# A change to a kernel

A Trainium2 kernel in raw Bass. Each change is traced through the code before it is run; then its result is given, and at the end why.

## The inputs

The reference program's inputs, by name, type and shape:

~~~text
x: float32 [4, 512, 512]
ctx_2048: float32 [4, 512, 512]
mask_Bx1xS2_ff0: float32 [4, 1, 512]
L0_attn_W_in: float32 [512, 1536]
L0_attn_b_in: float32 [1536]
L0_attn_W_out: float32 [512, 512]
L0_attn_b_out: float32 [512]
L0_attn_gamma: float32 [512]
L0_attn_beta: float32 [512]
L0_ffn_W_q: float32 [512, 128]
L0_ffn_keys: float32 [2, 64, 64]
L0_ffn_down_embed: float32 [1024, 512]
L0_ffn_up_embed: float32 [1024, 512]
L0_ffn_gate_w: float32 [512, 2048]
L0_ffn_up_w: float32 [512, 2048]
L0_ffn_down_w: float32 [2048, 512]
~~~

## The kernel

This version passes the check below. Parts that the changes do not touch are left out, as marked.

~~~python
from contextlib import ExitStack
import numpy as np
import concourse.bass as bass
from concourse import mybir
F32 = mybir.dt.float32
F32R = mybir.dt.float32r
BF16 = mybir.dt.bfloat16
I32 = mybir.dt.int32
U32 = mybir.dt.uint32
ALU = mybir.AluOpType
ACT = mybir.ActivationFunctionType
AX = mybir.AxisListType
P = 128
B, S, D = 4, 512, 512
KC = D // P
NT = B * S // P
TB = S // P
# ... lines 18 to 20 left out
GC = GF // P
NG = F // GF
NE, NK, TOPK, DQ = 1024, 64, 8, 64
LN_EPS = 1e-5
# ... lines 25 to 29 left out
UNITS = NG * TB
# ... lines 31 to 53 left out
        self.eng, self.sem, self.base, self.n = eng, sem, 0, 0
    def did(self, instruction):
        instruction.then_inc(self.sem, 1)
        self.n += 1
        return self.n
    def wait(self, n=None):
        self.eng.wait_ge(self.sem, self.base + (self.n if n is None else n))
def decoder_layer(nc, x, ctx, mask, w_in, b_in, w_out, b_out, gamma, beta, w_q, keys, down_embed, up_embed,
# ... lines 62 to 65 left out
    out_tiles = out.rearrange("b s d -> (b s) d").rearrange("(b k p h) d -> b k p (h d)", b=B, k=2, p=P)
# ... lines 67 to 73 left out
    with ExitStack() as whole:
        def sem(name):
            return whole.enter_context(nc.semaphore(name))
        def keep(name, shape, dt):
            return whole.enter_context(nc.sbuf_tensor(name, shape, dt))
        gu = [whole.enter_context(nc.psum_tensor(f"gu{i}", [P, 512], F32)) for i in range(4)]
        ob = [whole.enter_context(nc.psum_tensor(f"ob{i}", [P, 512], F32)) for i in range(4)]
        xall = keep("xall", [P, NT * D], F32)
# ... lines 82 to 84 left out
        neg_half = keep("neg_half", [P, 8], F32)
# ... lines 86 to 90 left out
        mv2 = keep("mv2", [P, TB, 2], F32)
        var2 = keep("var2", [P, TB], F32)
        rstd2 = keep("rstd2", [P, TB], F32)
        amax_x = keep("amax_x", [P, NT], F32)
        amax_c = keep("amax_c", [P, B], F32)
# ... lines 96 to 103 left out
        gate_s = [[w[:, 2 * s, D:3 * D].rearrange("p (c n) -> p c n", c=KC) for w in (w_hi, w_lo)] for s in range(2)]
        up_s = [[w[:, 2 * s + 1, D:3 * D].rearrange("p (c n) -> p c n", c=KC) for w in (w_hi, w_lo)] for s in range(2)]
        down_s = [[w[:, 2 * s:2 * s + GC, 0:D] for w in (w_hi, w_lo)] for s in range(2)]
        w_stage = [xhat[:, 2 * i:2 * i + 2].rearrange("p t n -> p (t n)") for i in range(2)]
        w_in_s = [sem("w_in0"), sem("w_in1")]
        whi_done, wlo_done, xm_in = sem("whi_done"), sem("wlo_done"), [sem(f"xm_in{b}") for b in range(B)]
# ... lines 110 to 120 left out
        with ExitStack() as first:
            def sb(name, shape, dt):
                return first.enter_context(nc.sbuf_tensor(name, shape, dt))
            wo_hi = sb("wo_hi", [P, KC, D], F32R)
            wo_lo = sb("wo_lo", [P, KC, D], F32R)
            stage = [sb(f"stage{i}", [P, KC * D], F32) for i in range(2)]
            xn_hi = sb("xn_hi", [P, KC, S], F32R)
            xn_lo = sb("xn_lo", [P, KC, S], F32R)
            xs = sb("xs", [P, 2, S], F32)
            qT = sb("qT", [P, KC, S], F32)
            y_hi = sb("y_hi", [P, KC, S], F32R)
            y_lo = sb("y_lo", [P, KC, S], F32R)
# ... lines 133 to 145 left out
            wgt = sb("wgt", [P, 2, 1], F32)
            ones_col = sb("ones_col", [P, 1], F32)
# ... lines 148 to 153 stand in the diff
            wq_raw, wo_raw = sem("wq_raw"), sem("wo_raw")
            gb_in, bq_in, bkv_in, hb_in = sem("gb_in"), sem("bq_in"), sem("bkv_in"), sem("hb_in")
            c_in, trig_in = sem("c_in"), sem("trig_in")
            w_hi_done, w_lo_done, wq_hi_done, wq_lo_done, wo_hi_done, wo_lo_done = (
                sem(n) for n in ("w_hi_done", "w_lo_done", "wq_hi_done", "wq_lo_done", "wo_hi_done", "wo_lo_done"))
            half_done = sem("half_done")
            var_ready, rstd_ready = sem("var_ready"), sem("rstd_ready")
            xhat_done, xt_mm, xs_done, hi_done, lo_done = sem("xhat_done"), sem("xt_mm"), sem("xs_done"), sem("hi_done"), sem("lo_done")
            kv_mm, kv_out, sq_done, wgt_ready, prod_done, asum_mm = (sem(n) for n in ("kv_mm", "kv_out", "sq_done", "wgt_ready", "prod_done", "asum_mm"))
            total_in, rsum_done, mix_mm, amul_done = sem("total_in"), sem("rsum_done"), sem("mix_mm"), sem("amul_done")
            qt_mm, qt_out, yhi_done, ylo_done = sem("qt_mm"), sem("qt_out"), sem("yhi_done"), sem("ylo_done")
# ... lines 165 to 171 stand in the diff
            CTX_ORDER = (B - 1, 0, 1, 2)
            def tile(j):
                return xall[:, j * D:(j + 1) * D]
# ... lines 175 to 184 stand in the diff
                    sp.dma_start(xall[:, b * TB * D:(b + 1) * TB * D].rearrange("p (k n) -> p k n", k=2), x_tiles[b]).then_inc(x_in[b], 16)
                def load_ctx(b):
                    sp.dma_start(stage[1][:].rearrange("p (c n) -> p c n", c=KC), ctx_v[:, b]).then_inc(c_in, 16)
                sp.dma_start(xall[:, 0:2 * D], x_tiles[0][:, 0]).then_inc(x_half, 16)
                sp.dma_start(xall[:, 2 * D:4 * D], x_tiles[0][:, 1]).then_inc(x_in[0], 16)
                sp.dma_start(ident[:], consts[:, C_ID:C_ID + P]).then_inc(ident_in, 16)
                for c in range(KC):
                    sp.dma_start(w_stage_of(c), w_in_v[c][:, D:3 * D]).then_inc(w_raw[c], 16)
                sp.dma_start(b_kv[:], b_in[D:3 * D].partition_broadcast(P)).then_inc(bkv_in, 16)
# ... lines 194 to 217 left out
            def _(pool):
# ... lines 219 to 226 left out
                def add_bias(b):
                    pool.wait_ge(xhat_done, TB * (b + 1))
                    if b == 0:
                        pool.wait_ge(half_done, 1)
                    nc.gpsimd.dma_start(xall[:, b * TB * D:(b + 1) * TB * D].rearrange("p (t n) -> p t n", t=TB), half_bo[:].unsqueeze(1).broadcast_to([P, TB, D]),
                                        accum_op=ALU.add).then_inc(xb_in, 16)
# ... lines 233 to 245 left out
                def z_rstd(b):
                    pool.wait_ge(var2_ready, b + 1)
                    if b:
                        pool.wait_ge(x1_done, TB * b)
                    nc.gpsimd.tensor_tensor(rstd2[:], var2[:], neg_half[:, 0:TB], ALU.pow).then_inc(rstd2_ready, 1)
                x_rstd(0)
                for b in range(B):
                    if b >= 2:
                        z_rstd(b - 2)
                    weight(b, 0)
# ... lines 256 to 276 stand in the diff
                    act.dma_start(dst[:], src.rearrange("(c p) -> p c", p=P), allow_slow_non_contiguous=True).then_inc(count, 16)
                act.wait_ge(s_pool_const, 1)
                nc.scalar.activation(warm[:], neg_half[:, 0:1], ACT.Copy)
                def high_w(c):
                    act.wait_ge(w_raw[c], 16)
                    nc.scalar.activation(w_hi[:, c, D:3 * D], w_stage_of(c), ACT.Copy).then_inc(w_hi_done, 1)
# ... lines 283 to 288 left out
                def scaled_x(b, c):
                    j = KC * b + c
                    act.wait_ge(xt_mm, j + 1)
                    if j >= 2:
                        act.wait_ge(lo_done, j - 1)
                    nc.scalar.activation(xs[:, c % 2], ob[c % 2][:], ACT.Identity, scale=gam[:, c:c + 1], bias=bet[:, c:c + 1]).then_inc(xs_done, 1)
                def high_x(b, c):
                    act.wait_ge(xs_done, KC * b + c + 1)
                    if b and c == 0:
                        act.wait_ge(qt_mm, KC * b)
                    nc.scalar.activation(xn_hi[:, c], xs[:, c % 2], ACT.Copy).then_inc(hi_done, 1)
                def high(b, c):
                    scaled_x(b, c)
                    high_x(b, c)
                def squares(b, i):
# ... lines 304 to 316 left out
                def query(b, c):
                    act.wait_ge(qt_mm, KC * b + c + 1)
                    if b:
                        act.wait_ge(ylo_done, KC * (b - 1) + c + 1)
                    elif c == 0:
                        act.wait_ge(wq_lo_done, 1)
                        act.wait_ge(bq_in, 16)
                    nc.scalar.activation(qT[:, c], ob[2 + c % 2][:], ACT.Identity, bias=b_q[:, c:c + 1]).then_inc(qt_out, 1)
                def high_y(b, c):
# ... lines 326 to 336 stand in the diff
                        act.wait_ge(c_amax, B)
                        act.wait_ge(scale_done, 1)
# ... lines 339 to 341 left out
                    nc.scalar.activation(stage[1][:], stage[1][:], ACT.Copy, scale=scale_c[:, 0:1]).then_inc(c_scaled, 1)
                    act.wait_ge(c_scaled, n + 1)
                    nc.scalar.activation(stage[0][:].bitcast(BF16)[:, 0:KC * D], stage[1][:], ACT.Abs, scale=ROUND_TO_4_BITS).then_inc(c_y, 1)
# ... lines 345 to 354 left out
                for b in range(B):
# ... lines 356 to 363 left out
                    squares(b, 2)
                    if b:
# ... lines 366 to 396 stand in the diff
                def x_stats(b, tiles):
                    for i in tiles:
                        own.did(nc.vector.bn_stats(stat6[:, i], tile(b * TB + i)))
                def x_variance(b):
                    own.wait()
                    for i in range(TB):
                        own.did(nc.vector.bn_aggr(mv[:, b * TB + i], stat6[:, i]))
                    own.wait()
# ... lines 405 to 426 left out
                def low(b, c):
                    dve.wait_ge(hi_done, KC * b + c + 1)
                    nc.vector.tensor_tensor(xn_lo[:, c], xs[:, c % 2], xn_hi[:, c].bitcast(F32), ALU.subtract).then_inc(lo_done, 1)
                def ctx_amax(b):
                    dve.wait_ge(c_in, 16 * (b + 1))
                    nc.vector.tensor_reduce(amax_c[:, b:b + 1], stage[1][:], AX.X, ALU.max, apply_absolute_value=True).then_inc(c_amax, 1)
                def ctx_quantise(n):
                    b = CTX_ORDER[n]
                    dve.wait_ge(c_y, n + 1)
                    own.did(nc.vector.scalar_tensor_tensor(stage[1][:], stage[0][:].bitcast(BF16)[:, 0:KC * D], ROUND_SUBNORMAL, stage[1][:], ALU.max, ALU.add))
                    own.wait()
                    nc.vector.scalar_tensor_tensor(ctx_q[:, b * KC * D:(b + 1) * KC * D], stage[0][:].bitcast(BF16)[:, 0:KC * D], ROUND_SUBNORMAL, stage[1][:], ALU.max, ALU.subtract).then_inc(c_quant, 1)
                def largest(amax):
                    nc.vector.tensor_reduce(amax1[:, 0:1], amax, AX.X, ALU.max).then_inc(amax_t, 1)
# ... lines 441 to 460 left out
                def products(b, i):
# ... lines 462 to 472 left out
                    own.did(nc.vector.scalar_tensor_tensor(sinp.rearrange("p (n t) -> p n t", t=2), k_t[:, 0:ROT].rearrange("p (n t) -> p n t", t=2), w_t,
                                                           v_t[:, 0:ROT].rearrange("p (n t) -> p n t", t=2)[:, :, ::-1], ALU.mult, ALU.mult))
                    own.wait()
                    cos2 = trig[:, i, 0].unsqueeze(2).broadcast_to([P, P, 2])
                    sin2 = trig[:, i, 1].unsqueeze(2).broadcast_to([P, P, 2])
                    own.did(nc.vector.tensor_tensor(cosp.rearrange("p (n t) -> p n t", t=2), both[:, 0:ROT].rearrange("p (n t) -> p n t", t=2), cos2, ALU.mult))
                    nc.vector.tensor_tensor(sinp.rearrange("p (n t) -> p n t", t=2), sinp.rearrange("p (n t) -> p n t", t=2), sin2, ALU.mult).then_inc(prod_done, 1)
                def multiplier(b):
# ... lines 481 to 491 stand in the diff
                    dve.wait_ge(xb_in, 16 * (b + 1))
                    nc.vector.scalar_tensor_tensor(tile(j), tile(j), 2.0, att_bank(b, i)[:], ALU.mult, ALU.add).then_inc(z_done, 1)
                    dve.wait_ge(z_done, j + 1)
                    own.did(nc.vector.bn_stats(stat6[:, i], tile(j)))
                def variance(tiles):
                    own.wait()
                    for i in tiles:
                        own.did(nc.vector.bn_aggr(mv2[:, i], stat6[:, i]))
# ... lines 500 to 514 stand in the diff
                x_stats(0, (2, 3))
                x_variance(0)
                normalise(0)
                for c in range(KC):
                    low_w(c)
                    low(0, c)
                dve.wait_ge(bkv_in, 16)
                dve.wait_ge(trig_in, 16)
                for b in range(B):
                    if b >= 2:
                        ctx_quantise(2 * b - 4)
                    add_kv_bias(b, 0)
                    if b == 0:
                        add_kv_bias(b, 1)
                        low_wq()
# ... lines 530 to 547 stand in the diff
                        multiplier(b - 1)
                        for c in range(KC):
# ... lines 550 to 561 stand in the diff
                    products(b, 2)
                    if b == 0:
# ... lines 564 to 614 stand in the diff
                scale_all(scale_x, 1)
                first_steps.append(own.base + own.n)
            @block.tensor
            def _(pe):
                def three(dst, lhs_hi, lhs_lo, rhs_hi, rhs_lo, start, stop):
                    nc.tensor.matmul(dst, lhs_hi, rhs_hi, start=start, stop=False)
                    nc.tensor.matmul(dst, lhs_hi, rhs_lo, start=False, stop=False)
                    return nc.tensor.matmul(dst, lhs_lo, rhs_hi, start=False, stop=stop)
# ... lines 623 to 628 left out
                def transposes(b, c):
# ... lines 630 to 633 left out
                    for i in range(TB):
                        if c == 0:
                            pe.wait_ge(xhat_done, TB * b + i + 1)
                        last = nc.tensor.transpose(ob[c % 2][:, i * P:(i + 1) * P], xhat[:, i, c * P:(c + 1) * P], ident[:])
                    last.then_inc(xt_mm, 1)
                def key_value(b, i, k):
# ... lines 640 to 646 left out
                    cols = slice(i * P, (i + 1) * P)
                    for part, w in ((0, w_hi), (1, w_lo)):
                        for n in range(2):
                            nc.tensor.matmul(gu[2 * (i % 2) + n][:], xn_hi[:, k, cols], w[:, k, (1 + n) * D:(2 + n) * D], start=(k == 0 and part == 0), stop=False)
                    for n in range(2):
                        last = nc.tensor.matmul(gu[2 * (i % 2) + n][:], xn_lo[:, k, cols], w_hi[:, k, (1 + n) * D:(2 + n) * D], start=False, stop=(k == KC - 1))
# ... lines 653 to 664 stand in the diff
                    nc.tensor.matmul(ob[1][:, 0:2], mix[:, 2], rsum[:, 6:8], start=False, stop=False, skip_group_check=True)
                    nc.tensor.matmul(ob[1][:, 2:4], ident[:], rsum[:, 2:4], start=False, stop=True, skip_group_check=True).then_inc(mix_mm, 1)
# ... lines 667 to 672 stand in the diff
                        pe.wait_ge(qt_out, KC * (b - 1) + 3 + c)
                    if b == 0 and c == 0:
                        pe.wait_ge(wq_lo_done, 1)
                    for k in range(KC):
# ... lines 677 to 696 stand in the diff
                transposes(0, 1)
                transposes(0, 2)
# ... lines 699 to 705 left out
                for b in range(B):
                    if b:
# ... lines 708 to 710 left out
                        token_sums(b - 1)
                    for k in range(KC):
                        key_value(b, 2, k)
                    if b:
# ... lines 715 to 720 stand in the diff
                        gather_largest(0)
                    query(b, 1)
                    if b == 1:
                        spread(0)
# ... lines 725 to 749 stand in the diff
                    for c in range(KC):
                        last = nc.tensor.transpose(gu[i][:, c * P:(c + 1) * P], xall[:, i * D + c * P:i * D + (c + 1) * P], ident[:])
                    last.then_inc(x1t_mm, 1)
                for i in range(TB):
                    attention(LAST, i)
                pe.wait_ge(z_done, NT - 3)
                gather_largest(1)
                spread(1)
        with ExitStack() as second:
            def sb(name, shape, dt):
                return second.enter_context(nc.sbuf_tensor(name, shape, dt))
# ... lines 761 to 778 left out
            denom = sb("denom", [P, NT], F32)
# ... lines 780 to 782 left out
            stat6b = sb("stat6b", [P, 2, TB, 6], F32)
# ... lines 784 to 789 stand in the diff
            ctx_f32 = ctx_q[:].bitcast(F32)
            qT = ctx_f32[:, 0:NT * P]
            routing = ctx_f32[:, NT * P:2 * NT * P].rearrange("p (b k s h n) -> p b k s h n", b=B, k=2, s=2, h=2)
# ... lines 793 to 801 left out
            key_in, x2_out, row_in, x2_in = sem("key_in"), [sem(f"x2_out{b}") for b in range(B)], sem("row_in"), [sem("x2_in0"), sem("x2_in1")]
            y_scaled, y_done, q_done, cross_mm, z2_done, v3_ready, r3_ready, x2_done, x2t_mm, h2_done, l2_done = (
                sem(n) for n in ("y_scaled", "y_done", "q_done", "cross_mm", "z2_done", "v3_ready", "r3_ready", "x2_done", "x2t_mm", "h2_done", "l2_done"))
            gate_mm, up_mm, silu_done, mid_done, hhi_done, hlo_done, down_mm, acc_done = (
                sem(n) for n in ("gate_mm", "up_mm", "silu_done", "mid_done", "hhi_done", "hlo_done", "down_mm", "acc_done"))
            query_mm, query_out, route_mm, route_out, soft_in, exp_done = (sem(n) for n in ("query_mm", "query_out", "route_mm", "route_out", "soft_in", "exp_done"))
# ... lines 808 to 813 stand in the diff
            def x1t_bank(b, i):
# ... lines 815 to 817 left out
            PICKS = [(t, k) for t in range(NT) for k in range(TOPK + 1)]
# ... lines 819 to 829 left out
            def _(sp):
# ... lines 831 to 872 left out
                waiting += [(unit_of_dot((TOPK + 1) * (t - 1) - 1), 1, t, 0) for t in range(2, NT)]
                for _, tokens, a, r in sorted(waiting):
                    if tokens:
# ... lines 876 to 887 stand in the diff
                return ap if r == 2 else ap.rearrange("p c n -> p (c n)")
            def stage_of(r, slot):
                if r == 2:
                    return w_stage[slot].rearrange("p (c n) -> p c n", c=GC)
                return w_stage[slot][:, 0:KC * P] if r == 3 else w_stage[slot]
            @block.gpsimd
            def _(pool):
                own = Steps(pool, s_psteps)
                own.base, own.n = 0, TB * B
                def low_w(m, g_set, r, slot):
                    pool.wait_ge(whi_done, m + 1)
                    hi, lo = parts(g_set, r)
                    nc.gpsimd.tensor_tensor(flat(lo, r), stage_of(r, slot), flat(hi, r).bitcast(F32), ALU.subtract).then_inc(wlo_done, 1)
                def low_h(n, c):
                    pool.wait_ge(hhi_done, GC * n + c + 1)
                    hi, lo = h_of(n)
# ... lines 904 to 943 left out
                def final_power(b):
                    pool.wait_ge(var_out, b + 1)
                    nc.gpsimd.tensor_tensor(rstd3[:, b % 2], var3[:, b % 2], neg_half[:, 0:TB], ALU.pow).then_inc(rstd_out, 1)
# ... lines 947 to 950 left out
                for n in range(BODY, UNITS):
# ... lines 952 to 957 left out
                        low_w(m, (n // TB + 1) % 2, n % TB - 1, m % 2)
# ... lines 959 to 965 stand in the diff
                    act.wait_ge(w_in_s[slot], 16 * ((m - slot) // 2 + 1))
# ... lines 967 to 969 left out
                    elif r == 2:
# ... lines 971 to 973 left out
                    hi = parts(g_set, r)[0]
# ... lines 975 to 1050 left out
                for n in range(BODY, UNITS):
# ... lines 1052 to 1057 left out
                    if n % TB and n // TB + 1 < NG:
                        g, r = n // TB + 1, n % TB - 1
# ... lines 1060 to 1065 stand in the diff
                own.base, own.n = 0, first_steps[0]
                def quantise(b, tiles):
                    for i in tiles:
# ... lines 1069 to 1076 left out
                def residual(b, tiles):
                    for i in tiles:
                        j = TB * b + i
                        dve.wait_ge(cross_mm, j + 1)
                        dve.wait_ge(xm_in[b], 16)
                        nc.vector.scalar_tensor_tensor(tile(j), ob[i][:], unscale[:], tile(j), ALU.mult, ALU.add).then_inc(z2_done, 1)
                        dve.wait_ge(z2_done, j + 1)
                        own.did(nc.vector.bn_stats(stat6[:, i], tile(j)))
                def variance(ready):
                    own.wait()
                    for i in range(TB):
                        own.did(nc.vector.bn_aggr(mv2[:, i], stat6[:, i]))
                    own.wait()
                    nc.vector.tensor_scalar(var2[:], mv2[:, :, 1], LN_EPS, None, ALU.add).then_inc(ready, 1)
# ... lines 1091 to 1244 left out
                def add_down(unit, i):
                    dve.wait_ge(down_mm, TB * unit + i + 1)
                    j = TB * (unit % TB) + i
                    nc.vector.tensor_tensor(tile(j), ob[i][:], tile(j), ALU.add).then_inc(acc_done, 1)
                def final_stats(b, i):
                    dve.wait_ge(acc_done, TB * (UNITS - TB + b) + i + 1)
                    own.did(nc.vector.bn_stats(stat6b[:, b % 2, i], tile(TB * b + i)))
                def final_variance(b):
                    own.wait()
                    for i in range(TB):
                        own.did(nc.vector.bn_aggr(mv3[:, b % 2, i], stat6b[:, b % 2, i]))
                    own.wait()
                    if b >= 2:
                        dve.wait_ge(rstd_out, b - 1)
                    nc.vector.tensor_scalar(var3[:, b % 2], mv3[:, b % 2, :, 1], LN_EPS, None, ALU.add).then_inc(var_out, 1)
                def final_normalise(b):
                    dve.wait_ge(rstd_out, b + 1)
                    for i in range(TB):
                        nc.vector.tensor_scalar(tile(TB * b + i), tile(TB * b + i), mv3[:, b % 2, i, 0:1], rstd3[:, b % 2, i:i + 1], ALU.subtract, ALU.mult).then_inc(y_out, 1)
                for n in range(BODY, UNITS):
# ... lines 1265 to 1273 left out
                    for i in range(TB):
                        add_down(n - 1, i)
                        if n > UNITS - TB:
                            final_stats(n - (UNITS - TB) - 1, i)
                    if n > UNITS - TB:
# ... lines 1279 to 1292 stand in the diff
                    nc.tensor.matmul(dst, lhs[0], rhs[0], start=start, stop=False)
                    nc.tensor.matmul(dst, lhs[0], rhs[1], start=False, stop=False)
                    return nc.tensor.matmul(dst, lhs[1], rhs[0], start=False, stop=stop)
                def transposes(b, tiles, bank, count, free, ready=None):
                    for i in tiles:
# ... lines 1298 to 1300 left out
                        for c in range(KC):
                            j = TB * b + i
                            last = nc.tensor.transpose(gu[bank(i)][:, c * P:(c + 1) * P], xall[:, j * D + c * P:j * D + (c + 1) * P], ident[:])
                        last.then_inc(count, 1)
                def cross(b, free):
                    for i in range(TB):
                        free(i)
                        pe.wait_ge(q_done, TB * b + i + 1)
                        for c in range(KC):
                            last = nc.tensor.matmul(ob[i][:], x_q[:, i, c], ctx_q[:, (b * KC + c) * D:(b * KC + c + 1) * D], start=(c == 0), stop=(c == KC - 1))
                        last.then_inc(cross_mm, 1)
                def gate_up(n, g_set, tb, c, w_loads, between=None):
                    cols = slice(tb * S, (tb + 1) * S)
# ... lines 1314 to 1316 left out
                    for k in range(KC):
                        last = three(gu[2 * c][:], [w[:, k, fs] for w in gate_s[g_set]], (x2_hi[:, k, cols], x2_lo[:, k, cols]), k == 0, k == KC - 1)
# ... lines 1319 to 1323 left out
                    for k in range(KC):
                        last = three(gu[2 * c + 1][:], [w[:, k, fs] for w in up_s[g_set]], (x2_hi[:, k, cols], x2_lo[:, k, cols]), k == 0, k == KC - 1)
# ... lines 1326 to 1429 left out
~~~

## The check

Each version is built for the chip and then run in the instruction-level simulator with its race detector on. The run must end, and the outputs must be finite and agree with the reference within bounds. A version can fail by a data race, a semaphore race, a deadlock, NaN or inf, wrong values, a read of memory that it has not written, or a refusal by the build. The simulator fills memory that was never written with NaN and refuses most reads of bytes that still belong to an earlier tile. The race detector takes semaphore waits and drains, with what follows from them, as order. Queue order serves between TensorE's matmuls and transposes, except in the row-tile case below; on another engine it does not order a compute instruction's write after an earlier compute instruction's read, whatever the distance. It also counts as data races, when nothing orders them, two engines on one PSUM bank and 32-partition quadrant, reads included; two matmuls from different row tiles of one tiling mode into one bank and quadrant; and two Pool instructions in which different Q7 cores both read or both write the same 16 partitions, the cores being counted from each operand's start partition. A wait on an engine's compute instruction covers its earlier compute instructions. Most reads of SBUF or PSUM bytes last written under another tensor's name are refused, padding included.

## Change 1, to the kernel above

~~~diff
--- before.py
+++ after.py
@@ -148,6 +148,7 @@
             rsum = sb("rsum", [P, 8], F32)
             amul = sb("amul", [P, KC], F32)
             warm = sb("warm", [P, 1], F32)
+            minus_m2 = sb("minus_m2", [P, TB], F32)
             x_in = [sem(f"x_in{b}") for b in range(B)]
             x_half = sem("x_half")
             w_raw = [sem(f"w_raw{c}") for c in range(KC)]
@@ -165,7 +166,7 @@
             att_mm, xb_in, z_done, var2_ready, rstd2_ready = (sem(n) for n in ("att_mm", "xb_in", "z_done", "var2_ready", "rstd2_ready"))
             c_amax, c_scaled, c_y, c_quant = (sem(n) for n in ("c_amax", "c_scaled", "c_y", "c_quant"))
             amax_t, amax_b = sem("amax_t"), sem("amax_b")
-            x1_done = sem("x1_done")
+            x1_done, x1_centred, x1_scaled, minus_ready, x1_shifted = (sem(n) for n in ("x1_done", "x1_centred", "x1_scaled", "minus_ready", "x1_shifted"))
             arow_done, scale_done = sem("arow_done"), sem("scale_done")
             block = first.enter_context(nc.Block())
             LAST = B - 1
@@ -175,10 +176,8 @@
             def w_stage_of(c):
                 return stage[c // 2][:, (c % 2) * 2 * D:(c % 2 + 1) * 2 * D]
             def att_bank(b, i):
-                return ob[(2 + i) % TB] if b == LAST else ob[2 + i % 2]
+                return ob[(2 + i) % TB] if b >= LAST - 1 else ob[2 + i % 2]
             scale_bank = (ob[1], ob[2])
-            def y_of(b):
-                return (xn_hi, xn_lo) if b == LAST else (y_hi, y_lo)
             @block.sync
             def _(sp):
                 def load_x(b):
@@ -256,21 +255,29 @@
                     if b < LAST:
                         x_rstd(b + 1)
                     weight(b, 1)
+                    if b:
+                        add_bias(b - 1)
                     weight(b, 2)
                     add_products(b, 1)
                     add_products(b, 2)
                     weight(b, 3)
                     add_products(b, 3)
-                    add_bias(b)
-                for s, part in enumerate((gate_s[0], up_s[0])):
-                    pool.wait_ge(whi_done, s + 1)
-                    nc.gpsimd.tensor_tensor(part[1], w_stage[s].rearrange("p (c n) -> p c n", c=KC), part[0].bitcast(F32), ALU.subtract).then_inc(wlo_done, 1)
+                add_bias(LAST)
+                def minus_mean2(cols):
+                    nc.gpsimd.tensor_scalar(minus_m2[:, cols], mv2[:, cols, 0], -1.0, None, ALU.mult).then_inc(minus_ready, 1)
+                def last_z_rstd(cols):
+                    nc.gpsimd.tensor_tensor(rstd2[:, cols], var2[:, cols], neg_half[:, cols], ALU.pow).then_inc(rstd2_ready, 1)
+                pool.wait_ge(x1_done, TB * (LAST - 1))
+                pool.wait_ge(var2_ready, LAST)
+                minus_mean2(slice(0, TB))
+                last_z_rstd(slice(0, TB))
                 add_mask(0)
-                z_rstd(2)
                 for i in range(TB):
+                    pool.wait_ge(x1_scaled, i + 1)
                     pool.wait_ge(var2_ready, LAST + i + 1)
-                    pool.wait_ge(x1_done, TB * (LAST - 1) + i + 1)
-                    nc.gpsimd.tensor_tensor(rstd2[:, i:i + 1], var2[:, i:i + 1], neg_half[:, 0:1], ALU.pow).then_inc(rstd2_ready, 1)
+                    if i < TB - 1:
+                        minus_mean2(slice(i, i + 1))
+                    last_z_rstd(slice(i, i + 1))
             @block.scalar
             def _(act):
                 for dst, src, count in ((gam, gamma, gb_in), (bet, beta, gb_in), (b_q, b_in[0:D], bq_in)):
@@ -326,11 +333,9 @@
                     act.wait_ge(qt_out, KC * b + c + 1)
                     if c == 0:
                         act.wait_ge(amul_done, b + 1)
-                        if b == LAST:
-                            act.wait_ge(qt_mm, KC * B)
-                        elif b:
+                        if b:
                             act.wait_ge(att_mm, TB * b)
-                    nc.scalar.activation(y_of(b)[0][:, c], qT[:, c], ACT.Copy, scale=amul[:, c:c + 1]).then_inc(yhi_done, 1)
+                    nc.scalar.activation(y_hi[:, c], qT[:, c], ACT.Copy, scale=amul[:, c:c + 1]).then_inc(yhi_done, 1)
                 def ctx_scale(n):
                     act.wait_ge(c_in, 16 * (B + n))
                     if n == 0:
@@ -366,31 +371,56 @@
                         for c in range(KC):
                             high_y(b - 1, c)
                     if b == LAST:
-                        squares(b, 3)
+                        break
                     query(b, 0)
                     query(b, 1)
-                    if b < LAST:
-                        squares(b, 3)
-                    if b == LAST:
-                        act.wait_ge(kv_mm, NT)
-                        for s, part in enumerate((gate_s[0], up_s[0])):
-                            act.wait_ge(w_in_s[s], 16)
-                            nc.scalar.activation(part[0], w_stage[s].rearrange("p (c n) -> p c n", c=KC), ACT.Copy).then_inc(whi_done, 1)
+                    squares(b, 3)
                     query(b, 2)
-                    if b < LAST:
-                        scaled_x(b + 1, 0)
-                        scaled_x(b + 1, 1)
+                    scaled_x(b + 1, 0)
+                    scaled_x(b + 1, 1)
                     query(b, 3)
-                    if b < LAST:
-                        high_x(b + 1, 0)
-                        high_x(b + 1, 1)
-                        high(b + 1, 2)
-                        high(b + 1, 3)
+                    high_x(b + 1, 0)
+                    high_x(b + 1, 1)
+                    high(b + 1, 2)
+                    high(b + 1, 3)
                     if b in (1, 2):
                         ctx_scale(2 * b - 2)
+                def centre_x1(b, i):
+                    j = TB * b + i
+                    act.wait_ge(minus_ready, 1 + (i + 1 if b == LAST else 0))
+                    nc.scalar.activation(tile(j), tile(j), ACT.Identity, bias=minus_m2[:, i:i + 1]).then_inc(x1_centred, 1)
+                def scale_x1(b, i):
+                    j = TB * b + i
+                    act.wait_ge(rstd2_ready, LAST + (i + 1 if b == LAST else 0))
+                    if b == LAST:
+                        act.wait_ge(x1_done, TB * b + i + 1)
+                    else:
+                        act.wait_ge(x1_centred, i + 1)
+                    nc.scalar.activation(tile(j), tile(j), ACT.Copy, scale=rstd2[:, i:i + 1]).then_inc(x1_scaled, 1)
+                squares(LAST, 3)
+                act.wait_ge(kv_mm, NT)
+                for s, part in enumerate((gate_s[0], up_s[0])):
+                    act.wait_ge(w_in_s[s], 16)
+                    nc.scalar.activation(part[0], w_stage[s].rearrange("p (c n) -> p c n", c=KC), ACT.Copy).then_inc(whi_done, 1)
+                query(LAST, 0)
+                query(LAST, 1)
+                for i in range(2):
+                    centre_x1(LAST - 1, i)
+                    scale_x1(LAST - 1, i)
                 copy_sums(LAST)
+                query(LAST, 2)
+                for i in range(2, TB):
+                    centre_x1(LAST - 1, i)
+                    scale_x1(LAST - 1, i)
+                query(LAST, 3)
                 for c in range(KC):
                     high_y(LAST, c)
+                for i in range(TB - 1):
+                    centre_x1(LAST, i)
+                    if i:
+                        scale_x1(LAST, i - 1)
+                for i in range(2, TB):
+                    scale_x1(LAST, i)
             @block.vector
             def _(dve):
                 own = Steps(dve, s_steps)
@@ -481,11 +511,10 @@
                     dve.wait_ge(mix_mm, b + 1)
                     nc.vector.tensor_scalar(amul[:], ob[1][:, 0:KC], 0.5, 0.5, ALU.mult, ALU.add).then_inc(amul_done, 1)
                 def low_y(b, c):
-                    hi, lo = y_of(b)
                     dve.wait_ge(yhi_done, KC * b + c + 1)
                     if c == 0:
                         dve.wait_ge(amul_done, b + 1)
-                    nc.vector.scalar_tensor_tensor(lo[:, c], qT[:, c], amul[:, c:c + 1], hi[:, c].bitcast(F32), ALU.mult, ALU.subtract).then_inc(ylo_done, 1)
+                    nc.vector.scalar_tensor_tensor(y_lo[:, c], qT[:, c], amul[:, c:c + 1], y_hi[:, c].bitcast(F32), ALU.mult, ALU.subtract).then_inc(ylo_done, 1)
                 def residual(b, i):
                     j = TB * b + i
                     dve.wait_ge(att_mm, j + 1)
@@ -500,15 +529,28 @@
                     own.wait()
                     a, e = tiles[0], tiles[-1] + 1
                     nc.vector.tensor_scalar(var2[:, a:e], mv2[:, a:e, 1], LN_EPS, None, ALU.add).then_inc(var2_ready, 1)
+                def largest_x1(j):
+                    nc.vector.tensor_reduce(amax_x[:, j:j + 1], tile(j), AX.X, ALU.max, apply_absolute_value=True).then_inc(x1_done, 1)
                 def finish_x1(b, i):
                     j = TB * b + i
-                    if b == LAST:
-                        dve.wait_ge(rstd2_ready, LAST + i + 1)
-                    else:
-                        dve.wait_ge(rstd2_ready, b + 1)
+                    dve.wait_ge(rstd2_ready, b + 1)
                     own.did(nc.vector.tensor_scalar(tile(j), tile(j), mv2[:, i, 0:1], rstd2[:, i:i + 1], ALU.subtract, ALU.mult))
                     own.wait()
-                    nc.vector.tensor_reduce(amax_x[:, j:j + 1], tile(j), AX.X, ALU.max, apply_absolute_value=True).then_inc(x1_done, 1)
+                    largest_x1(j)
+                def largest_late(i):
+                    dve.wait_ge(x1_scaled, i + 1)
+                    largest_x1(TB * (LAST - 1) + i)
+                def largest_centred(i):
+                    dve.wait_ge(x1_centred, TB + i + 1)
+                    largest_x1(TB * LAST + i)
+                def shift_last():
+                    j = TB * LAST + TB - 1
+                    nc.vector.tensor_scalar(tile(j), tile(j), mv2[:, TB - 1, 0:1], None, ALU.subtract).then_inc(x1_shifted, 1)
+                    dve.wait_ge(x1_shifted, 1)
+                    largest_x1(j)
+                def low_ffn(s, part):
+                    dve.wait_ge(whi_done, s + 1)
+                    nc.vector.tensor_tensor(part[1], w_stage[s].rearrange("p (c n) -> p c n", c=KC), part[0].bitcast(F32), ALU.subtract).then_inc(wlo_done, 1)
                 dve.wait_ge(x_half, 16)
                 x_stats(0, (0, 1))
                 dve.wait_ge(x_in[0], 16)
@@ -530,18 +572,23 @@
                         products(b, 0)
                     if b < LAST:
                         next_stats(b + 1)
+                    else:
+                        for i in range(TB):
+                            finish_x1(1, i)
                     if b == 0:
                         dve.wait_ge(hb_in, 16)
                         nc.vector.tensor_scalar(half_bo[:], half_bo[:], 0.5, None, ALU.mult).then_inc(half_done, 1)
-                    if b == 1:
-                        ctx_amax(1)
                     if b:
                         add_kv_bias(b, 1)
                         products(b, 0)
+                    if b == 1:
+                        ctx_amax(2)
                     if b < LAST:
                         normalise(b + 1)
                     if b == 1:
-                        ctx_amax(2)
+                        ctx_amax(3)
+                        dve.wait_ge(c_amax, B)
+                        largest(amax_c[:])
                     add_kv_bias(b, 2)
                     products(b, 1)
                     if b:
@@ -550,12 +597,8 @@
                             low_y(b - 1, c)
                     else:
                         low_wo()
-                    if b == 1:
-                        ctx_amax(3)
-                        dve.wait_ge(c_amax, B)
-                        largest(amax_c[:])
-                    if b >= 2:
-                        ctx_quantise(2 * b - 3)
+                    if b == 2:
+                        ctx_quantise(1)
                     add_kv_bias(b, 3)
                     if b == 1:
                         scale_row(0)
@@ -564,51 +607,59 @@
                         ctx_amax(0)
                     if b == 1:
                         scale_all(scale_c, 0)
+                    if b == 2:
+                        for i in range(TB):
+                            finish_x1(0, i)
                     if b == LAST:
+                        break
+                    if b:
                         products(b, 3)
-                    if b >= 2:
-                        for i in range(TB):
-                            finish_x1(b - 2, i)
-                    if 0 < b < LAST:
-                        products(b, 3)
-                    if b < LAST:
-                        low(b + 1, 0)
-                        low(b + 1, 1)
+                    low(b + 1, 0)
+                    low(b + 1, 1)
                     if b:
                         residual(b - 1, 0)
-                    if b < LAST:
-                        low(b + 1, 2)
-                        low(b + 1, 3)
+                    low(b + 1, 2)
+                    low(b + 1, 3)
                     if b == 0:
                         products(b, 3)
-                    if b:
-                        residual(b - 1, 1)
-                        if b == LAST:
-                            multiplier(LAST)
-                            low_y(LAST, 0)
-                            low_y(LAST, 1)
-                        residual(b - 1, 2)
-                        if b == LAST:
-                            low_y(LAST, 2)
-                            low_y(LAST, 3)
-                        residual(b - 1, 3)
+                        ctx_amax(1)
+                    if b:
+                        for i in range(1, TB):
+                            residual(b - 1, i)
                         variance(range(TB))
-                finish_x1(2, 0)
-                finish_x1(2, 1)
+                residual(LAST - 1, 0)
+                products(LAST, 3)
+                for i in range(1, TB):
+                    residual(LAST - 1, i)
+                variance(range(TB))
+                ctx_quantise(3)
+                for s, part in enumerate((gate_s[0], up_s[0])):
+                    low_ffn(s, part)
+                multiplier(LAST)
+                largest_late(0)
+                largest_late(1)
+                largest_late(2)
+                for c in range(KC):
+                    low_y(LAST, c)
+                largest_late(3)
                 residual(LAST, 0)
+                dve.wait_ge(rstd2_ready, LAST)
                 variance((0,))
-                finish_x1(2, 2)
-                finish_x1(2, 3)
                 residual(LAST, 1)
                 variance((1,))
-                finish_x1(LAST, 0)
+                largest_centred(0)
                 residual(LAST, 2)
                 variance((2,))
-                finish_x1(LAST, 1)
+                largest_centred(1)
                 residual(LAST, 3)
                 variance((3,))
-                finish_x1(LAST, 2)
-                finish_x1(LAST, 3)
+                shift_last()
+                largest_centred(2)
+                dve.wait_ge(rstd2_ready, LAST + TB)
+                own.wait()
+                dve.wait_ge(x1_done, NT)
+                own.did(nc.vector.tensor_tensor(amax_x[:, TB * LAST:NT], amax_x[:, TB * LAST:NT], rstd2[:], ALU.mult))
+                own.wait()
                 dve.wait_ge(x1_done, NT)
                 largest(amax_x[:])
                 scale_row(1)
@@ -653,12 +704,16 @@
                     if k == KC - 1:
                         last.then_inc(kv_mm, 1)
                 def token_sums(b):
+                    if b == LAST:
+                        pe.wait_ge(z_done, TB * (b - 1) + 3)
                     pe.wait_ge(total_in, 16 * 3 * (b + 1))
                     pe.wait_ge(prod_done, TB * b + 1)
                     for c in range(8):
                         last = nc.tensor.matmul(ob[0][:, c:c + 1], total[:, c * P:(c + 1) * P], ones_col[:], start=(c == 0), stop=(c == 7), skip_group_check=True)
                     last.then_inc(asum_mm, 1)
                 def mix_sums(b):
+                    if b == LAST:
+                        pe.wait_ge(z_done, TB * (b - 1) + 4)
                     pe.wait_ge(rsum_done, b + 1)
                     nc.tensor.matmul(ob[1][:, 0:2], mix[:, 0], rsum[:, 0:2], start=True, stop=False, skip_group_check=True)
                     nc.tensor.matmul(ob[1][:, 0:2], mix[:, 1], rsum[:, 4:6], start=False, stop=False, skip_group_check=True)
@@ -667,6 +722,8 @@
                 def query(b, c):
                     if c >= 2:
                         pe.wait_ge(qt_out, KC * b + c - 1)
+                    elif b == LAST:
+                        pe.wait_ge(z_done, TB * (b - 1) + 1 + c)
                     elif b >= 2:
                         pe.wait_ge(z_done, TB * (b - 2) + 3 + c)
                     elif b:
@@ -677,20 +734,21 @@
                         last = three(ob[2 + c % 2][:], w_hi[:, k, c * P:(c + 1) * P], w_lo[:, k, c * P:(c + 1) * P], xn_hi[:, k], xn_lo[:, k], k == 0, k == KC - 1)
                     last.then_inc(qt_mm, 1)
                 def attention(b, i):
-                    hi, lo = y_of(b)
-                    if b == LAST:
-                        if i < 2:
-                            pe.wait_ge(z_done, TB * (b - 1) + 3 + i)
-                        elif i == 3:
-                            pe.wait_ge(amul_done, B)
+                    if b < LAST - 1:
+                        if i >= 2:
+                            pe.wait_ge(z_done, TB * b + i - 1)
+                        else:
+                            pe.wait_ge(qt_out, KC * (b + 1) + 3 + i)
                     elif i >= 2:
-                        pe.wait_ge(z_done, TB * b + i - 1)
+                        pe.wait_ge(*((rsum_done, b + 1), (amul_done, b + 1))[i - 2])
+                    elif b == LAST:
+                        pe.wait_ge(qt_out, KC * b + 3 + i)
                     else:
-                        pe.wait_ge(qt_out, KC * (b + 1) + 3 + i)
+                        pe.wait_ge(z_done, TB * (b - 1) + 3 + i)
                     for k in range(KC):
                         if i == 0:
                             pe.wait_ge(ylo_done, KC * b + k + 1)
-                        last = three(att_bank(b, i)[:], hi[:, k, i * P:(i + 1) * P], lo[:, k, i * P:(i + 1) * P], wo_hi[:, k], wo_lo[:, k], k == 0, k == KC - 1)
+                        last = three(att_bank(b, i)[:], y_hi[:, k, i * P:(i + 1) * P], y_lo[:, k, i * P:(i + 1) * P], wo_hi[:, k], wo_lo[:, k], k == 0, k == KC - 1)
                     last.then_inc(att_mm, 1)
                 pe.wait_ge(ident_in, 16)
                 transposes(0, 0)
@@ -715,6 +773,8 @@
                         mix_sums(b - 1)
                     for k in range(KC):
                         key_value(b, 3, k)
+                    if b == LAST:
+                        break
                     query(b, 0)
                     if b == 1:
                         pe.wait_ge(amul_done, 1)
@@ -725,25 +785,26 @@
                     query(b, 2)
                     if b == 1:
                         pe.wait_ge(scale_done, 1)
-                    if b < LAST:
-                        transposes(b + 1, 0)
-                        transposes(b + 1, 1)
+                    transposes(b + 1, 0)
+                    transposes(b + 1, 1)
                     query(b, 3)
                     if b == 1:
                         pe.wait_ge(wo_lo_done, 1)
                     if b:
                         attention(b - 1, 0)
-                    if b < LAST:
-                        transposes(b + 1, 2)
-                        transposes(b + 1, 3)
-                    if b == LAST:
-                        token_sums(LAST)
-                    if b:
-                        attention(b - 1, 1)
-                        if b == LAST:
-                            mix_sums(LAST)
-                        attention(b - 1, 2)
-                        attention(b - 1, 3)
+                    transposes(b + 1, 2)
+                    transposes(b + 1, 3)
+                    if b:
+                        for i in range(1, TB):
+                            attention(b - 1, i)
+                for i in range(TB):
+                    attention(LAST - 1, i)
+                query(LAST, 0)
+                query(LAST, 1)
+                token_sums(LAST)
+                query(LAST, 2)
+                mix_sums(LAST)
+                query(LAST, 3)
                 pe.wait_ge(x1_done, TB)
                 for i in range(TB):
                     pe.wait_ge(kv_out, NT - 1 + i // 2)
@@ -784,6 +845,7 @@
             mv3 = sb("mv3", [P, 2, TB, 2], F32)
             var3 = sb("var3", [P, 2, TB], F32)
             rstd3 = sb("rstd3", [P, 2, TB], F32)
+            minus_mean = sb("minus_mean", [P, TB], F32)
             y_q = [scratch[:, i * D:(i + 1) * D] for i in range(TB)]
             m_q = [half[:, i * D:(i + 1) * D] for half in (scratch[:, 7 * D:8 * D].bitcast(BF16), x2_tok[0][:].bitcast(BF16)) for i in range(2)]
             x_q = scratch[:, 4 * D:6 * D].bitcast(BF16).rearrange("p (t c n) -> p t c n", t=TB, c=KC)
@@ -808,6 +870,7 @@
             idx_ready, row_got, dot_done, gate_done, coef_done, pick_done = sem("idx_ready"), [sem(f"row_got{k}") for k in range(TOPK)], sem("dot_done"), sem("gate_done"), sem("coef_done"), sem("pick_done")
             key_zero, rows_clear = sem("key_zero"), sem("rows_clear")
             var_out, rstd_out, y_out, stored = sem("var_out"), sem("rstd_out"), sem("y_out"), sem("stored")
+            minus_done, centred, y_act = sem("minus_done"), sem("centred"), sem("y_act")
             block = second.enter_context(nc.Block())
             def tile(j):
                 return xall[:, bass.ds(j * D, D)]
@@ -876,12 +939,19 @@
                         load_x2(a)
                     else:
                         load(load_index(a, r), a, r)
-                for b in range(B):
+                for b in range(B - 1):
                     for k in range(2):
-                        sp.wait_ge(y_out, TB * b + 2 * k + 2)
+                        if b == B - 2:
+                            sp.wait_ge(y_act, 2 * k + 2)
+                        else:
+                            sp.wait_ge(y_out, TB * b + 2 * k + 2)
                         j = TB * b + 2 * k
                         sp.dma_start(out_tiles[b, k], xall[:, j * D:(j + 2) * D]).then_inc(stored, 16)
-                sp.wait_ge(stored, 16 * 2 * B)
+                for i in range(TB):
+                    sp.wait_ge(y_out, TB * (B - 2) + i + 1)
+                    j = TB * (B - 1) + i
+                    sp.dma_start(out_tiles[B - 1, i // 2][:, (i % 2) * D:(i % 2 + 1) * D], xall[:, j * D:(j + 1) * D]).then_inc(stored, 16)
+                sp.wait_ge(stored, 16 * (2 * (B - 1) + TB))
             def parts(g_set, r):
                 return (gate_s[g_set], up_s[g_set], down_s[g_set], wq_s)[r]
             def flat(ap, r):
@@ -959,7 +1029,9 @@
                     if n > UNITS - TB:
                         final_power(n - (UNITS - TB) - 1)
                     follow(n, 2)
-                final_power(B - 1)
+                for at, cols in enumerate((slice(0, 1), slice(1, 2), slice(2, 4))):
+                    pool.wait_ge(var_out, B + at)
+                    nc.gpsimd.tensor_tensor(rstd3[:, (B - 1) % 2, cols], var3[:, (B - 1) % 2, cols], neg_half[:, cols], ALU.pow).then_inc(rstd_out, 1)
             @block.scalar
             def _(act):
                 def high_w(m, g, g_set, r, slot):
@@ -1060,6 +1132,13 @@
                         m = load_index(g, r)
                         high_w(m, g, g % 2, r, m % 2)
                     experts(n, 2)
+                b = B - 2
+                act.wait_ge(rstd_out, b + 1)
+                act.wait_ge(minus_done, 1)
+                for i in range(TB):
+                    nc.scalar.activation(tile(TB * b + i), tile(TB * b + i), ACT.Identity, bias=minus_mean[:, i:i + 1]).then_inc(centred, 1)
+                    act.wait_ge(centred, i + 1)
+                    nc.scalar.activation(tile(TB * b + i), tile(TB * b + i), ACT.Copy, scale=rstd3[:, b % 2, i:i + 1]).then_inc(y_act, 1)
             @block.vector
             def _(dve):
                 own = Steps(dve, s_steps)
@@ -1279,14 +1358,32 @@
                         final_variance(n - (UNITS - TB) - 1)
                     dve.wait_ge(acc_done, TB * n)
                     experts(n, 2)
+                nc.vector.tensor_scalar(minus_mean[:], mv3[:, (B - 2) % 2, :, 0], -1.0, None, ALU.mult).then_inc(minus_done, 1)
+                def last_variance(tiles):
+                    own.wait()
+                    for i in tiles:
+                        own.did(nc.vector.bn_aggr(mv3[:, (B - 1) % 2, i], stat6b[:, (B - 1) % 2, i]))
+                    own.wait()
+                    a, e = tiles[0], tiles[-1] + 1
+                    nc.vector.tensor_scalar(var3[:, (B - 1) % 2, a:e], mv3[:, (B - 1) % 2, a:e, 1], LN_EPS, None, ALU.add).then_inc(var_out, 1)
+                def last_normalise(i):
+                    j = TB * (B - 1) + i
+                    dve.wait_ge(rstd_out, B + min(i, 2))
+                    nc.vector.tensor_scalar(tile(j), tile(j), mv3[:, (B - 1) % 2, i, 0:1], rstd3[:, (B - 1) % 2, i:i + 1], ALU.subtract, ALU.mult).then_inc(y_out, 1)
                 add_down(UNITS - 1, 0)
                 final_stats(B - 1, 0)
-                final_normalise(B - 2)
+                add_down(UNITS - 1, 1)
+                final_stats(B - 1, 1)
+                last_variance((0,))
+                add_down(UNITS - 1, 2)
+                final_stats(B - 1, 2)
+                last_variance((1,))
+                last_normalise(0)
+                add_down(UNITS - 1, 3)
+                final_stats(B - 1, 3)
+                last_variance((2, 3))
                 for i in range(1, TB):
-                    add_down(UNITS - 1, i)
-                    final_stats(B - 1, i)
-                final_variance(B - 1)
-                final_normalise(B - 1)
+                    last_normalise(i)
             @block.tensor
             def _(pe):
                 def three(dst, lhs, rhs, start, stop):
~~~

### Trace

1. The hunks in order.
- Buffers and semaphores: `minus_m2` [P, 4] F32 is new. So are `x1_centred`, `x1_scaled`, `minus_ready` and `x1_shifted`.
- `att_bank` spreads batches 2 and 3 over ob[2], ob[3], ob[0], ob[1]. `y_of` is gone, so every batch uses `y_hi`/`y_lo`.
- Pool: `add_bias(b-1)` moves into trip b. The first FFN low parts leave Pool. `minus_mean2` and `last_z_rstd` are new.
- ACT: the last trip breaks out early. `centre_x1` and `scale_x1` work in place on tiles 8..15.
- DVE: `finish_x1(1)` moves. `largest_late`, `largest_centred`, `shift_last` and `low_ffn` are new, the context reductions are reordered, and `amax_x[:, 12:16]` is multiplied by `rstd2`.
- PE: the last queries come after `attention(2, ·)`, with new `z_done`, `rsum_done` and `amul_done` waits.
- Second block: `minus_mean`, `minus_done`, `centred` and `y_act` are new. Batch 2 is normalised on ACT, the last batch per tile, and the stores are split.

2. `att_bank`: does a bank collide? Batch 2 puts i = 0..3 in ob[2], ob[3], ob[0], ob[1].
- `attention(2, 0)` and `(2, 1)` wait for `z_done` 7 and 8. These are `residual(1, 2)` and `(1, 3)`, the last readers of ob[2] and ob[3].
- i = 2 waits for `rsum_done` 3 and i = 3 for `amul_done` 3, for the sums in ob[0] and ob[1].
- `query(3, 0)` and `(3, 1)` wait for `z_done` 9 and 10, `token_sums(3)` for 11 and `mix_sums(3)` for 12. Each equals the residual that frees its bank.
- `attention(3, 0)` and `(3, 1)` wait for `qt_out` 15 and 16, the readers of queries 2 and 3. These banks are covered.

3. `y_hi` reuse: `high_y(3, 0)` waits for `att_mm` 12, all of batch 2's attention. `low_y(3, c)` waits for `yhi_done`, so the overwrite of `y_lo` follows too. Closed by `act.wait_ge(att_mm, TB * b)`.

4. Pool `add_bias`: does the move starve DVE?
- `residual(0, 0)` in DVE's trip 1 waits for `xb_in` 16. Pool issues that after `weight(1, 1)`, for which DVE has already issued the bias of tile 1.
- `residual(2, 0)` waits for 48, issued in Pool's trip 3 before `weight(3, 2)`.
- `products(3, 3)` follows `residual(2, 0)`. Pool reaches `add_products(3, 3)` only later. No cycle.

5. First uses of `minus_m2` and `rstd2`.
- Pool waits for `x1_done` 8 and `var2_ready` 3, which are `finish_x1(0)` plus `finish_x1(1)` and three full variances. It then brings `minus_ready` to 1 and `rstd2_ready` to 3.
- `centre_x1(2, i)` waits for `minus_ready` 1 and `scale_x1(2, i)` for `rstd2_ready` 3 and `x1_centred` i+1. The counts agree.
- DVE's `variance((0,))` overwrites `mv2` and `var2` only after `dve.wait_ge(rstd2_ready, LAST)`. That covers Pool's earlier mean read.
- Pool's later write of column i waits for `x1_scaled` i+1, so ACT's batch 2 reads of that column are finished. Batch 3 column i needs `var2_ready` 4+i, which `variance((i,))` gives. The columns are ordered.

6. Deadlock around the late ACT work?
- `centre_x1(2, 0)` needs `variance(range(TB))` of batch 2, hence attention 2, whose `y` comes from `high_y(2, ·)` in ACT's trip 3, before the break.
- DVE's `low_ffn` needs only ACT's two copies, which precede `query(3, 0)`. `multiplier(3)` needs PE's sums, with `copy_sums(3)` after the first two scalings, and these do not need `multiplier(3)`.
- The bodies of `copy_sums` and `add_mask` are left out. Printed lines show no cycle.

7. The `x1_done` count. Every increment comes from `largest_x1`, on DVE, in this order:
- `finish_x1(0, ·)`: 1..4. `finish_x1(1, ·)`: 5..8. `largest_late(0..3)`: 9..12.
- `largest_centred(0)`: 13, tile 12.
- `largest_centred(1)`: 14, tile 13.
- `shift_last()`, which ends in `largest_x1(j)` with j = 15: 15, tile 15.
- `largest_centred(2)`: 16, tile 14.

8. Who waits on those values? `scale_x1(LAST, i)` has `act.wait_ge(x1_done, TB * b + i + 1)`.
- i = 0 waits for 13 and scales tile 12. It matches.
- i = 1 waits for 14 and scales tile 13. It matches.
- i = 2 waits for 15 and scales tile 14. Value 15 is the reduction of tile 15; tile 14's reduction gives 16.
- i = 3 waits for 16 and scales tile 15, whose reduction is earlier. It is safe.

9. Does another wait order `scale_x1(LAST, 2)` behind the read of tile 14?
- Its other wait is `rstd2_ready` 6. Pool gives that after `x1_scaled` 3 and `var2_ready` 6, the latter from `variance((2,))`, which DVE issues before both reductions.
- ACT's preceding instructions are `centre_x1(3, 2)` and `scale_x1(3, 1)`. The latter waits for `x1_done` 14, still too early.
- DVE's side, `dve.wait_ge(x1_centred, TB + i + 1)`, is 7 and orders only the centring before the reduction.

So ACT's write `tile(14) = tile(14) * rstd2[:, 2]` and DVE's `tensor_reduce` read of `tile(14)` have no order. After increment 15 DVE starts that reduction while the same increment can release ACT. A mixed read could also leave a wrong maximum in `amax_x`, but the missing order comes first.

10. Remaining first-block places.
- `shift_last` writes tile 15 after `variance((3,))`, whose `own.wait()` covers the `bn_stats` read. `x1_shifted` orders its reduction.
- The product over `amax_x[:, 12:16]` waits for `rstd2_ready` 7 and `x1_done` 16. Both are right, and `own.wait()` precedes `largest`.
- `low_ffn` writes the low weights after `whi_done`, which follows `kv_mm` 16. PE no longer reads them as key/value weights.

11. Second block.
- ACT waits for `rstd_out` 3 and `minus_done` 1, then writes tiles 8..11. `rstd_out` 3 follows `var_out` 3, after batch 2's additions and statistics.
- `y_out` reaches 8 for batches 0 and 1 and 9..12 for the last. SP waits for `TB * (B - 2) + i + 1` = 9..12. Ten stores give 160, and `16 * (2 * 3 + 4)` is 160.
- Last-batch powers raise `rstd_out` to 4, 5, 6. `B + min(i, 2)` is 4, 5, 6, 6. It closes.

12. Weighing: the new SBUF tensors are 16 bytes per partition each, and the operands are SBUF with legal engines. No certain deadlock or illegal operand appears. The one fault is the swapped order of `shift_last()` and `largest_centred(2)` against `scale_x1(LAST, 2)`'s wait for 15. The missing edge exists on every schedule, so the race detector is expected to report a data race on tile 14 of `xall` between ACT and DVE, near the end of the first block.

Verdict before the run: it fails with a data race (chance of passing: 4 in 100).

### Result

The version failed with a data race.

~~~text
RaceCondition: Single-core race (core 0)
READ(xall) without proper synchronization with prior op WRITE(xall) which is Activation instruction #132, but this READ is only synchronized with Activation instructions through #130.
Prior Instruction I-593 : ACT Activation wait:S[minus_ready]>=4 out=[dt.float32@xall_set+7168:[[8192, 128], [1, 512]]] in=[dt.float32@xall_set+7168:[[8192, 128], [1, 512]], dt.float32@minus_m2_set+2:[[4, 128], [1, 1]], 1, 0] func=ActivationFunctionType.Identity  update:S[x1_centred]++1
Current Instruction I-599 : ACT Activation wait:S[x1_done]>=15 out=[dt.float32@xall_set+7168:[[8192, 128], [1, 512]]] in=[dt.float32@xall_set+7168:[[8192, 128], [1, 512]], 0, dt.float32@rstd2_set+2:[[4, 128], [1, 1]], 0] func=ActivationFunctionType.Copy  update:S[x1_scaled]++1
Prior Instruction Traceback:
  File 
~~~

## Trying a fix

Steps 7 and 8 found it. I-599 is `scale_x1(LAST, 2)`, released by `x1_done` 15; `xall_set+7168` is tile 14. The reported pair is ACT's own I-593 centring, #132: `shift_last()`'s 15 never waits for `x1_centred` 7, so cover ends at #130.

~~~diff
--- before.py
+++ after.py
@@ -654,6 +654,6 @@
                 residual(LAST, 3)
                 variance((3,))
+                largest_centred(2)
                 shift_last()
-                largest_centred(2)
                 dve.wait_ge(rstd2_ready, LAST + TB)
                 own.wait()
~~~

Tile 14's reduction now gives `x1_done` 15 behind `x1_centred` 7, so it orders both the centring and the reduction before I-599; tile 15 gives 16, which `scale_x1(LAST, 3)` awaits. The centring needs only `minus_ready` 4, from `var2_ready` 6 and `x1_scaled` 3, so no cycle appears. No count or space changes. The remaining risk is a second fault hidden in the second block or in left-out lines. Chance of passing: 87 in 100.

The patched version passed the check.

The run confirms that reducing tile 14 before tile 15 leaves no fault the check sees; the patched version was not run on a chip. The patch cures the fault: increment 15 now follows both the centring and the reduction of tile 14. It gives up the chance for DVE to shift and reduce tile 15 while tile 14's centring is awaited. The run also answers the forecast's doubt about a hidden second fault, for the check only.

## Why change 1 failed

Between compute instructions outside TensorE the check takes only waits and drains, with what follows from them, as order, so there a read of an engine's own earlier write needs a wait that leads back to that write, or a drain. Before the change `finish_x1` did the normalisation and the reduction on DVE, with `own.wait()` between them, and ACT did not write tile 14 there.

On a chip, value 15 releases ACT's in-place scale while DVE starts reducing tile 14. The Trainium skill's page "Trainium Architecture — The Big Picture" calls unsynchronised concurrent access to the same memory a real hazard; a scaled value read there would be multiplied by `rstd2` again (not run).

The trace in hindsight. Step 8 decided it: tile 14 waits for 15 while its reduction gives 16.

Step 12 is false in "a data race on tile 14 of `xall` between ACT and DVE": the reported pair is ACT's centring write and ACT's scaling read. Step 9 saw both ACT instructions but tested only the order against DVE's read. That DVE pair is real in the failing code and the message does not name it; the patched version does not have it, since tile 14's reduction now gives the 15 that its scale awaits.

Step 6 left cycles through `copy_sums` and `add_mask` open. The patched version keeps the rest of the change and ends, which settles those doubts and the bank, `rstd2` and store counts for the check only.

To carry over. When a counting semaphore's wait is computed from a tile index, list the increments in the order the producer issues them. Ask also whether the wait carries the order for an earlier in-place write on the waiting engine itself.
